# Layer 0 row gather: one tile in every 22nd group moves from the Pool queue's indirect DMA to single-row loads on the sync queue

A Trainium2 kernel in raw Bass, reviewed for correctness before it was run.

## The reference

~~~python
import numpy as np
import jax
import jax.numpy as jnp
def _softmax(x, axis=-1):
    return jax.nn.softmax(x, axis=axis)
def _gelu(x):
    return jax.nn.gelu(x, approximate=True)
def _silu(x):
    return jax.nn.silu(x)
def _sigmoid(x):
    return jax.nn.sigmoid(x)
def _layernorm(x, axis=-1, eps=1e-05):
    m = jnp.mean(x, axis=axis, keepdims=True)
    v = jnp.var(x, axis=axis, keepdims=True)
    return (x - m) / jnp.sqrt(v + eps)
def _scatter_add(tgt, idx, src, axis=0):
    return tgt.at[idx].add(src)
def _segment_sum(src, seg, n):
    return jax.ops.segment_sum(src, seg, n)
kernel_name = 'mk_gnn_resnorm_d2_gnn_r8_7e9587'
def setup_inputs(seed: int=0):
    np.random.seed(seed)
    _w = jnp.asarray
    def _rec_inputs():
        import jax
        import jax.numpy as jnp
        _gk = jax.random.key(seed)
        x = -0.0001006 + 1 * jax.random.normal(jax.random.fold_in(_gk, 1), (12500, 96), jnp.float32)
        _s = jax.random.randint(jax.random.fold_in(_gk, 2), (100000,), 0, 12500, jnp.int32)
        _d = jax.random.randint(jax.random.fold_in(_gk, 3), (100000,), 0, 12500, jnp.int32)
        _loop = jnp.arange(12500, dtype=jnp.int32)
        src = jnp.concatenate([_s, _d, _loop])
        dst = jnp.concatenate([_d, _s, _loop])
        _o = jnp.argsort(dst, stable=True)
        src = src[_o]
        dst = dst[_o]
        edge_attr_96 = 5.93493e-05 + 1.00006 * jax.random.normal(jax.random.fold_in(_gk, 12), (212500, 96), jnp.float32)
        return (x, src, dst, edge_attr_96)
    x, src, dst, edge_attr_96 = _rec_inputs()
    def _L0_gnn_setup():
        import jax, jax.numpy as jnp
        import numpy as np
        EPS = 1e-07
        BETA = 1.0
        key = jax.random.key(seed)
        k1, k2, k3, k4 = jax.random.split(key, 4)
        N, E, D_IN, D_OUT = (6250, 100000, 96, 96)
        feat = jax.random.normal(k1, (N, D_IN), dtype=jnp.float32)
        src = jax.random.randint(k2, (E,), 0, N, dtype=jnp.int32)
        dst = jax.random.randint(k3, (E,), 0, N, dtype=jnp.int32)
        W = jax.random.normal(k4, (D_IN, D_OUT), dtype=jnp.float32) / np.sqrt(D_IN)
        b = jnp.zeros((D_OUT,), dtype=jnp.float32)
        return {'feat': feat, 'src': src, 'dst': dst, 'W': W, 'b': b}
    _L0_gnn_all = _L0_gnn_setup()
    _L0_gnn_in = {k: v for k, v in _L0_gnn_all.items() if k in ('W', 'b')}
    del _L0_gnn_all
    def _L1_gnn_setup():
        import jax, jax.numpy as jnp
        import numpy as np
        N_NODES = 6250
        N_EDGES = 100000
        IN_DIM = 96
        NUM_HEADS = 8
        HEAD_DIM = IN_DIM // NUM_HEADS
        key = jax.random.key(seed)
        ks = jax.random.split(key, 11)
        s = 1.0 / np.sqrt(IN_DIM)
        return {'x': jax.random.normal(ks[0], (N_NODES, IN_DIM), dtype=jnp.float32), 'edge_index': jax.random.randint(ks[1], (2, N_EDGES), 0, N_NODES, dtype=jnp.int64), 'edge_attr': jax.random.normal(ks[2], (N_EDGES, IN_DIM), dtype=jnp.float32), 'Wq': jax.random.normal(ks[3], (IN_DIM, IN_DIM), dtype=jnp.float32) * s, 'bq': jax.random.normal(ks[4], (IN_DIM,), dtype=jnp.float32) * s, 'Wk': jax.random.normal(ks[5], (IN_DIM, IN_DIM), dtype=jnp.float32) * s, 'bk': jax.random.normal(ks[6], (IN_DIM,), dtype=jnp.float32) * s, 'We': jax.random.normal(ks[7], (IN_DIM, IN_DIM), dtype=jnp.float32) * s, 'be': jax.random.normal(ks[8], (IN_DIM,), dtype=jnp.float32) * s, 'Wv': jax.random.normal(ks[9], (IN_DIM, IN_DIM), dtype=jnp.float32) * s, 'bv': jax.random.normal(ks[10], (IN_DIM,), dtype=jnp.float32) * s}
    _L1_gnn_all = _L1_gnn_setup()
    _L1_gnn_in = {k: v for k, v in _L1_gnn_all.items() if k in ('Wq', 'bq', 'Wk', 'bk', 'We', 'be', 'Wv', 'bv')}
    del _L1_gnn_all
    return {'x': x, 'src': src, 'dst': dst, 'edge_attr_96': edge_attr_96, 'L0_gnn_W': _L0_gnn_in['W'], 'L0_gnn_b': _L0_gnn_in['b'], 'L1_gnn_Wq': _L1_gnn_in['Wq'], 'L1_gnn_bq': _L1_gnn_in['bq'], 'L1_gnn_Wk': _L1_gnn_in['Wk'], 'L1_gnn_bk': _L1_gnn_in['bk'], 'L1_gnn_We': _L1_gnn_in['We'], 'L1_gnn_be': _L1_gnn_in['be'], 'L1_gnn_Wv': _L1_gnn_in['Wv'], 'L1_gnn_bv': _L1_gnn_in['bv']}
def reference(x, src, dst, edge_attr_96, L0_gnn_W, L0_gnn_b, L1_gnn_Wq, L1_gnn_bq, L1_gnn_Wk, L1_gnn_bk, L1_gnn_We, L1_gnn_be, L1_gnn_Wv, L1_gnn_bv):
    import jax
    import jax.numpy as jnp
    def _L0_gnn_ref(feat, src, dst, W, b):
        import jax, jax.numpy as jnp
        import numpy as np
        EPS = 1e-07
        BETA = 1.0
        N = feat.shape[0]
        m = jax.nn.relu(feat[src]) + EPS
        logits = BETA * m
        seg_max = jax.ops.segment_max(logits, dst, num_segments=N)
        ex = jnp.exp(logits - seg_max[dst])
        denom = jax.ops.segment_sum(ex, dst, num_segments=N)
        a = ex / denom[dst]
        msg = jax.ops.segment_sum(a * m, dst, num_segments=N)
        feats = feat + msg
        return feats @ W + b
    def _L1_gnn_ref(x, edge_index, edge_attr, Wq, bq, Wk, bk, We, be, Wv, bv):
        import jax, jax.numpy as jnp
        import numpy as np
        N_NODES = 6250
        N_EDGES = 100000
        IN_DIM = 96
        NUM_HEADS = 8
        HEAD_DIM = IN_DIM // NUM_HEADS
        N = x.shape[0]
        H, D = (NUM_HEADS, HEAD_DIM)
        Q_h = (x @ Wq + bq).reshape(N, H, D)
        K_h = (x @ Wk + bk).reshape(N, H, D)
        V_h = (x @ Wv + bv).reshape(N, H, D)
        E = (edge_attr @ We + be).reshape(-1, H, D)
        src_idx = edge_index[0]
        dst_idx = edge_index[1]
        src = K_h[src_idx]
        dest = Q_h[dst_idx]
        score = src * dest / jnp.sqrt(jnp.asarray(D, x.dtype))
        score = score * E
        score = jnp.exp(jnp.clip(score.sum(-1, keepdims=True), -5.0, 5.0))
        msg = V_h[src_idx] * score
        wV = jax.ops.segment_sum(msg, dst_idx, num_segments=N)
        Z = jax.ops.segment_sum(score, dst_idx, num_segments=N)
        h_out = wV / (Z + 1e-06)
        return h_out.reshape(N, H * D)
    edge_index = jnp.stack([src, dst])
    x = _layernorm(x + _L0_gnn_ref(x, src, dst, L0_gnn_W, L0_gnn_b), axis=-1)
    x = _layernorm(x + _L1_gnn_ref(x, edge_index, edge_attr_96, L1_gnn_Wq, L1_gnn_bq, L1_gnn_Wk, L1_gnn_bk, L1_gnn_We, L1_gnn_be, L1_gnn_Wv, L1_gnn_bv), axis=-1)
    return x
_drawn_inputs = setup_inputs
def setup_inputs(seed=0):
    import zlib
    import numpy as np
    out = dict(_drawn_inputs(seed))
    spreads = {'L0_gnn_b': (0.0, 0.1)}
    factors = {}
    for name, (base, spread) in spreads.items():
        noise = np.random.default_rng([zlib.crc32(name.encode()), seed]).standard_normal(out[name].shape)
        drawn = base * np.exp(spread * noise) if base else spread * noise
        out[name] = jnp.asarray(drawn.astype(out[name].dtype))
    for name, factor in factors.items():
        out[name] = (out[name] * factor).astype(out[name].dtype)
    return out
~~~

## The kernel before

This version passed the check below.

Parts that the change does not touch are left out, as marked.

~~~python
from contextlib import ExitStack
import concourse.bass as bass
from concourse import mybir
from concourse.alu_op_type import AluOpType as ALU
FP32 = mybir.dt.float32
I32 = mybir.dt.int32
ACT = mybir.ActivationFunctionType
AX = mybir.AxisListType
DVE_ENGINE = mybir.EngineType.DVE
PE_ENGINE = mybir.EngineType.PE
POOL_ENGINE = mybir.EngineType.Pool
ACT_ENGINE = mybir.EngineType.Activation
SP_ENGINE = mybir.EngineType.SP
P = 128
NODES, EDGES, D, HEADS = 12500, 212500, 96, 8
HD = D // HEADS
NT = -(-NODES // P)
ET = -(-EDGES // P)
G = 4
NG = -(-ET // G)
TAIL_ROWS = -(-(EDGES - (ET - 1) * P) // 32) * 32
WIN = 64
CT = 4
CN = CT * P
NC = -(-NT // CT)
PER = -(-(CN * EDGES) // (NODES * G * P))
LAG = 4
RINGC = 4
RN = RINGC * CN
SW = RN + WIN
SLOTS = RINGC * CT
W0 = 2 * D
R0 = 8
R1 = 6
RO = 4
RE = 4
QA = 3
XP = 7
XN = NT // XP
W1 = D + HEADS
TINY = 1e-37
LIMIT = 64.0
EPS_MSG, EPS_LN, EPS_Z, CLIP = 1e-7, 1e-5, 1e-6, 5.0
def tiles_of_group(g):
    return min(G, ET - g * G)
def tiles_of_chunk(c):
    return min(CT, NT - c * CT)
def last_group(c):
    return min(PER * (c + 1) + LAG, NG - 1)
def build(nc, x, src_pt, dst_pt, first, ids, edge_t, w0, wqkv, we, out):
    ctx = ExitStack()
    with ctx:
        def sb(name, shape, dt=FP32):
            return ctx.enter_context(nc.sbuf_tensor(name, shape, dt))
        def ps(name, shape, dt=FP32):
            return ctx.enter_context(nc.psum_tensor(name, shape, dt))
        def sem(name):
            return ctx.enter_context(nc.semaphore(name))
        query = nc.dram_tensor("query", (NT * P + P, D), FP32, kind="Internal").ap()
        key_value = nc.dram_tensor("key_value", (NT * P, 2 * D), FP32, kind="Internal").ap()
        state0 = nc.dram_tensor("state0", (NT * P, 3 * D), FP32, kind="Internal").ap()
        state1 = nc.dram_tensor("state1", (NT * P, W1), FP32, kind="Internal").ap()
        projection = nc.dram_tensor("projection", (P, D), FP32, kind="Internal").ap()
        x1 = sb("x1", [P, NT, D])
        sums0 = sb("sums0", [P, SLOTS * W0])
        sums1 = sb("sums1", [W1, SW])
        rows = sb("rows", [P, R1, G, 2 * D])
        src_i = sb("src_i", [P, NG * G], I32)
        rel = sb("rel", [P, NG, G])
        lane = sb("lane", [P, NG, G])
        base = sb("base", [P, NG], I32)
        slot = sb("slot", [1, NG], I32)
        halves = sb("halves", [1, NG, 2], I32)
        done_to = sb("done_to", [P, (NG // PER + 2) * PER], I32)
        ahead = sb("ahead", [P, NG])
        ex = sb("ex", [P, 2, G, 2 * D])
        onehot = sb("onehot", [P, RO, G, P])
        onehot_t = sb("onehot_t", [P, 2, 2, P])
        ea = sb("ea", [D + 1, RE, G, P])
        qw = sb("qw", [P, RE, 2 * D])
        prod = sb("prod", [P, 2, G, D])
        score = sb("score", [P, 2, G, HEADS])
        vals = sb("vals", [P, 2, G, W1])
        merged = sb("merged", [P, CT, D])
        mt = sb("mt", [D + 1, CN])
        x1t = sb("x1t", [D + 1, CN])
        qkv = sb("qkv", [P, 2, CT, 3 * D])
        ys = sb("ys", [P, CT, D])
        outs = sb("outs", [P, 2, CT, D])
        bn = sb("bn", [P, CT, 6])
        mv = sb("mv", [P, CT, 2])
        inv = sb("inv", [P, CT])
        std = sb("std", [P, CT])
        zr = sb("zr", [P, CT, HEADS])
        iota_i = sb("iota_i", [P, P], I32)
        iota_w = sb("iota_w", [P, P])
        ident = sb("ident", [P, P])
# ... lines 98 to 106 left out
        gneg = sb("gneg", [P, 1])
        flag = sb("flag", [1, 1], I32)
        xr = rows[:, :, :, :].rearrange("p a b c -> p (a b c)")[:, 0:R0 * G * D].rearrange(
            "p (a b c) -> p a b c", b=G, c=D)
        dst_i = qkv[:, :, :, :].rearrange("p a b c -> p (a b c)")[:, 0:NG * G].bitcast(I32)
        line = qkv[0:1, :, :, :].rearrange("p a b c -> p (a b c)")
        e_ids = line[:, 0:2 * P].bitcast(I32)
        e_state, e_row, e_diff, e_query, e_proj, e_prod = (
            line[:, lo * D:hi * D] for lo, hi in ((3, 6), (6, 8), (8, 10), (10, 11), (11, 12), (12, 13)))
        onehot1 = onehot[:, :, :, :].rearrange("p a b c -> p (a b c)")[:, 0:RO * G * WIN].rearrange(
            "p (a b c) -> p a b c", b=G, c=WIN)
        banks = ps("banks", [P, 8, 512])
        ps_sum0 = [banks[:, b, 0:W0] for b in range(2)]
        ps_mt = banks[0:D, 2, :]
        ps_relu = [banks[:, 6 + b, 0:G * D].rearrange("p (a b) -> p a b", b=D) for b in range(2)]
        ps_y = banks[:, 2, 0:CT * D].rearrange("p (a b) -> p a b", b=D)
        ps_xt = banks[0:D, 3, :]
        ps_qkv = [banks[:, 4 + b, 0:3 * D] for b in range(2)]
        ps_misc = banks[:, 7, :]
        ps_e = [banks[:, b, 0:G * D] for b in range(2)]
        ps_q = [banks[:, 2 + b, 0:G * D] for b in range(2)]
        ps_t = banks[:, 4, 0:2 * P]
        ps_sum1 = [banks[0:W1, 5 + b, 0:WIN] for b in range(2)]
        ps_z = banks[:, 7, 0:CT * W1].rearrange("p (a b) -> p a b", b=W1)
        s_src = [sem(f"s_src{b}") for b in range(2)]
        s_dst = sem("s_dst")
        s_x = [sem(f"s_x{b}") for b in range(XP)]
        s_w = sem("s_w")
        s_const = sem("s_const")
        s_init = sem("s_init")
        s_dve = sem("s_dve")
        s_both = sem("s_both")
        s_flat = sem("s_flat")
        s_top = sem("s_top")
        s_spread = sem("s_spread")
        s_gneg = sem("s_gneg")
        s_flag = sem("s_flag")
        s_wi = sem("s_wi")
        s_row = [sem(f"s_row{r}") for r in range(R0)]
        s_relu = sem("s_relu")
        s_exp = sem("s_exp")
        s_p = sem("s_p")
        s_oh = sem("s_oh")
        s_sum = sem("s_sum")
        s_add = sem("s_add")
        s_zero = sem("s_zero")
        s_back0 = sem("s_back0")
        s_ma = sem("s_ma")
        s_msg = sem("s_msg")
        s_mtr = sem("s_mtr")
        s_mt = sem("s_mt")
        s_yx = sem("s_yx")
        s_y = sem("s_y")
        s_bn = sem("s_bn")
        s_ag = sem("s_ag")
        s_ve = sem("s_ve")
        s_var = sem("s_var")
        s_std = sem("s_std")
        s_norm = sem("s_norm")
        s_xtr = sem("s_xtr")
        s_x1t = sem("s_x1t")
        s_qkv = sem("s_qkv")
        s_ev = sem("s_ev")
        s_kvw = [sem(f"s_kvw{b}") for b in range(2)]
        s_pad = sem("s_pad")
        s_row1 = [sem(f"s_row1_{r}") for r in range(R1)]
        s_ea = [sem(f"s_ea{r}") for r in range(RE)]
        s_qw = [sem(f"s_qw{r}") for r in range(RE)]
# ... lines 175 to 219 left out
        s_pst = sem("s_pst")
        why = "first nodes of the groups are node numbers, and the ring's columns are below its length"
        def irregular(engine, kind):
            engine.wait_ge(s_flag, 1)
            return nc.values_load_multi_w_load_instructions(
                flag[0:1, 0:1], engines=[kind], min_val=0, max_val=1,
                skip_runtime_bounds_check_because="it is 0 or 1")[1][0]
        def group_values(kind, table, g, top):
            n = min(4, NG - g)
            return nc.values_load_multi_w_load_instructions(
                table[0:1, g:g + n], engines=[kind], min_val=0, max_val=top,
                skip_runtime_bounds_check_because=why)[1]
        def ring(c):
            return (c % RINGC) * CN
        def slots(c, n):
            lo = (c % RINGC) * CT * W0
            return sums0[:, lo:lo + n * W0].rearrange("p (k c) -> p k c", c=W0)
        block = ctx.enter_context(nc.Block())
        @block.sync
        def _(sp):
            def store_tables(c):
                b, n = c % 2, tiles_of_chunk(c)
                sp.wait_ge(s_ev, c * CT + n)
                lo, hi = c * CN, c * CN + n * P
                sp.dma_start(query[lo:hi, :].rearrange("(k p) c -> p k c", p=P),
                             qkv[:, b, 0:n, 0:D]).then_inc(s_kvw[b], 16)
                sp.dma_start(key_value[lo:hi, :].rearrange("(k p) c -> p k c", p=P),
                             qkv[:, b, 0:n, D:3 * D]).then_inc(s_kvw[b], 16)
            def store_out(c):
# ... lines 249 to 251 left out
            def tables_written():
                for b in range(2):
                    sp.wait_ge(s_kvw[b], 32 * ((NC + 1 - b) // 2))
            sp.dma_start(src_i[:, 0:R0 * G], src_pt[:, 0:R0 * G]).then_inc(s_src[0], 16)
            sp.dma_start(dst_i[:, :], dst_pt).then_inc(s_dst, 16)
            sp.dma_start(base[:, :], first.to_broadcast([P, NG])).then_inc(s_dst, 16)
            sp.dma_start(src_i[:, R0 * G:NG * G], src_pt[:, R0 * G:NG * G]).then_inc(s_src[1], 16)
            for b in range(XP):
                sp.dma_start(x1[:, b * XN:(b + 1) * XN, :], x[b * XN * P:(b + 1) * XN * P, :].rearrange(
# ... lines 261 to 264 left out
            sp.wait_ge(s_init, 1)
            sp.dma_start(query[NT * P:NT * P + P, :], zeros[:, 0:D]).then_inc(s_pad, 16)
            def edge_by_edge(gathers, s_edge, s_loaded, s_done, s_stored, state, new_state, before_tile=None):
                with sp.Fori(0, NG) as g:
                    for k in range(G):
                        t = g * G + k
                        sp.dma_start(e_ids, ids[bass.ds(t, 1), :]).then_inc(s_edge, 16)
                        sp.wait_ge(s_edge, g * (16 * G) + 16 * (k + 1))
                        sp.nop(nofuse=True)
                        if before_tile:
                            before_tile(g, k)
                        with sp.Fori(0, P) as u:
                            src, dst = (nc.values_load_multi_w_load_instructions(
                                e_ids[0:1, bass.ds(u + lo, 1)], engines=[SP_ENGINE], min_val=0, max_val=NT * P - 1,
                                skip_runtime_bounds_check_because="ids are node numbers")[1][0] for lo in (0, P))
                            rows_of = {"src": src, "dst": dst, "edge": u}
                            for to, table, which in gathers:
                                sp.dma_start(to, table[bass.ds(rows_of[which], 1), :]).then_inc(s_loaded, 16)
                            sp.wait_ge(s_done, g * (G * P) + u + (k * P + 1))
                            sp.nop(nofuse=True)
                            sp.dma_start(state[bass.ds(dst, 1), :], new_state).then_inc(s_stored, 16)
                            sp.wait_ge(s_stored, g * (16 * G * P) + u * 16 + (k * 16 * P + 16))
                            sp.nop(nofuse=True)
            with sp.If(1 - irregular(sp, SP_ENGINE)):
                def load_edges(g):
                    r, n = g % RE, tiles_of_group(g)
                    if g >= RE:
                        sp.wait_ge(s_ee, g - RE + 1)
                    sp.dma_start(ea[0:D, r, 0:n, :], edge_t[g].rearrange("c (k e) -> c k e", e=P)[:, 0:n, :]
                                 ).then_inc(s_ea[r], 16)
                def load_queries(g, node):
                    r = g % RE
                    if g >= RE:
                        sp.wait_ge(s_qe, g - RE + 1)
                    for half in range(2):
                        sp.dma_start(qw[half * WIN:(half + 1) * WIN, r, half * D:(half + 1) * D],
                                     query[bass.ds(node, WIN), :]).then_inc(s_qw[r], 16)
                for g in range(RE):
                    load_edges(g)
                for c in range(NC):
                    store_tables(c)
                sp.wait_ge(s_pad, 16)
                tables_written()
                for g in range(-QA, NG):
                    ahead_of = g + QA
                    if ahead_of < NG:
                        if ahead_of % 4 == 0:
                            nodes = group_values(SP_ENGINE, base, ahead_of, NT * P - 1)
                        load_queries(ahead_of, nodes[ahead_of % 4])
                    if g >= 0 and g + RE < NG:
                        load_edges(g + RE)
                    for c in range(NC):
                        if last_group(c) + 10 == g:
                            store_out(c)
                for c in range(NC):
                    if last_group(c) + 10 >= NG:
                        store_out(c)
                sp.nop(nofuse=True)
            with sp.If(irregular(sp, SP_ENGINE)):
                flat0 = state0.rearrange("(k p) c -> p k c", p=P)
                flat1 = state1.rearrange("(k p) c -> p k c", p=P)
                sp.dma_start(flat0, zeros[:, :].unsqueeze(1).to_broadcast([P, NT, 3 * D])).then_inc(s_prep, 16)
                sp.dma_start(flat1, zeros[:, 0:W1].unsqueeze(1).to_broadcast([P, NT, W1])).then_inc(s_prep, 16)
                sp.wait_ge(s_prep, 32)
                edge_by_edge([(e_row[:, 0:D], x, "src"), (e_state, state0, "dst")], s_eids, s_load, s_new,
                             s_store, state0, e_state)
                for c in range(NC):
                    lo, n = c * CN, tiles_of_chunk(c)
                    if c >= RINGC:
                        sp.wait_ge(s_zero, c - RINGC + 2)
                    sp.dma_start(slots(c, n), state0[lo:lo + n * P, D:3 * D].rearrange("(k p) c -> p k c", p=P)
                                 ).then_inc(s_back0, 16)
                    store_tables(c)
                tables_written()
                def project(g, k):
                    sp.dma_start(ea[0:D, 0, 0, :], edge_t[bass.ds(g, 1)].rearrange("a c n -> (a c) n")
                                 [:, k * P:(k + 1) * P]).then_inc(s_tin1, 16)
                    sp.wait_ge(s_pcp, g * G + (k + 1))
                    sp.nop(nofuse=True)
                    sp.dma_start(projection, prod[:, 0, 0, :]).then_inc(s_pst, 16)
                    sp.wait_ge(s_pst, g * (16 * G) + 16 * (k + 1))
                    sp.nop(nofuse=True)
                edge_by_edge([(e_row, key_value, "src"), (e_query, query, "dst"), (e_state[:, 0:W1], state1, "dst"),
                              (e_proj, projection, "edge")], s_eids1, s_load1, s_new1, s_store1, state1,
                             e_state[:, 0:W1], project)
                for c in range(NC):
                    lo, n = c * CN, tiles_of_chunk(c) * P
                    if c >= RINGC:
                        sp.wait_ge(s_zero1, c - RINGC + 2)
                    with nc.allow_non_contiguous_dma(reason="the ordered path turns its rows over"):
                        sp.dma_start(sums1[:, ring(c):ring(c) + n],
                                     state1[lo:lo + n, :].rearrange("n c -> c n")).then_inc(s_back1, 16)
                    store_out(c)
                sp.nop(nofuse=True)
            for b in range(2):
                sp.wait_ge(s_out[b], 16 * ((NC + 1 - b) // 2))
        @block.gpsimd
        def _(pool):
            pool.iota(iota_i[:, :], pattern=[[1, P]], base=0, channel_multiplier=0).then_inc(s_const, 1)
            pool.memset(ident[:, :], 1.0).then_inc(s_const, 1)
            pool.wait_ge(s_const, 2)
            pool.affine_select(out=ident[:, :], in_=ident[:, :], compare_op=ALU.is_equal, fill=0.0,
                               base=0, pattern=[[-1, P]], channel_multiplier=1).then_inc(s_const, 1)
            pool.iota(done_to[:, :], pattern=[[CN, NG // PER + 2], [0, PER]], base=-CN,
                      channel_multiplier=0).then_inc(s_const, 1)
            def gather(g, r, to, table, s):
                for u in range(tiles_of_group(g)):
                    n = TAIL_ROWS if g * G + u == ET - 1 else P
                    pool.indirect_dma_start(
                        out=to[0:n, r, u, :], out_offset=None, in_=table,
                        in_offset=bass.IndirectOffsetOnAxis(ap=src_i[0:n, g * G + u:g * G + u + 1], axis=0)
                    ).then_inc(s, 16)
            pool.wait_ge(s_src[0], 16)
            for g in range(R0):
                gather(g, g, xr, x, s_row[g])
            pool.wait_ge(s_src[1], 16)
            with pool.If(1 - irregular(pool, POOL_ENGINE)):
                for g in range(R0, NG):
                    pool.wait_ge(s_relu, g - R0 + 1)
                    gather(g, g % R0, xr, x, s_row[g % R0])
                for b in range(2):
                    pool.wait_ge(s_kvw[b], 32 * ((NC + 1 - b) // 2))
                for g in range(NG):
                    if g >= R1:
                        pool.wait_ge(s_vals, g - R1 + 1)
                    gather(g, g % R1, rows, key_value, s_row1[g % R1])
                pool.nop(nofuse=True)
        @block.tensor
        def _(pe):
            pe.wait_ge(s_const, 4)
            pe.wait_ge(s_both, 2)
            for j in range(2):
                last = nc.tensor.transpose(ps_misc[0:1, j * P:(j + 1) * P], both[:, j:j + 1], ident[:, :])
            last.then_inc(s_flat, 1)
            pe.wait_ge(s_top, 1)
            pe.wait_ge(s_init, 1)
            nc.tensor.matmul(ps_misc[:, 2 * P:2 * P + 1], ones[:, :], top1[:, 2:3], start=True,
                             stop=True).then_inc(s_spread, 1)
            pe.wait_ge(s_wi, 1)
            pe.wait_ge(s_w, 48)
            def turn_merged(c):
                pe.wait_ge(s_msg, c + 1)
                if c:
                    pe.wait_ge(s_yx, c)
                for u in range(tiles_of_chunk(c)):
                    last = nc.tensor.transpose(ps_mt[:, u * P:(u + 1) * P], merged[:, u, :], ident[:, :])
                last.then_inc(s_mtr, 1)
            def nodes_out(c):
                pe.wait_ge(s_mt, c + 1)
                for u in range(tiles_of_chunk(c)):
                    last = nc.tensor.matmul(ps_y[:, u, :], mt[:, u * P:(u + 1) * P], w0_sb[:, :], start=True, stop=True)
                last.then_inc(s_y, 1)
            def turn_nodes(c):
# ... lines 418 to 423 left out
            def project_nodes(c):
                pe.wait_ge(s_x1t, c + 1)
                for u in range(tiles_of_chunk(c)):
# ... lines 427 to 429 left out
                    nc.tensor.matmul(ps_qkv[k % 2], x1t[:, u * P:(u + 1) * P], wqkv_sb[:, :],
                                     start=True, stop=True).then_inc(s_qkv, 1)
            def turn_sums(c, n_added):
                pe.wait_ge(s_add1, n_added)
# ... lines 434 to 437 left out
                for u in range(tiles_of_chunk(c)):
                    lo = ring(c) + u * P
                    last = nc.tensor.transpose(ps_z[:, u, :], sums1[:, lo:lo + P], ident[0:W1, 0:W1])
                last.then_inc(s_z, 1)
            with pe.If(1 - irregular(pe, PE_ENGINE)):
                def sum_rows(g):
                    b, r, n = g % 2, g % RO, tiles_of_group(g)
                    pe.wait_ge(s_oh, g + 1)
                    pe.wait_ge(s_p, g + 1)
# ... lines 447 to 452 left out
                def node_stages(at):
                    for c in range(NC):
                        if last_group(c) + 1 == at:
                            turn_merged(c)
                        if last_group(c) + 3 == at:
                            nodes_out(c)
                        if last_group(c) + 7 == at:
                            turn_nodes(c)
                        if last_group(c) + 8 == at:
                            project_nodes(c)
                for g in range(NG):
# ... lines 464 to 467 left out
                pe.wait_ge(s_add, NG)
                pe.wait_ge(s_norm, NC)
                pe.wait_ge(s_x1t, NC)
                pe.wait_ge(s_ev, NT)
                def edge_products(g):
                    b, r = g % 2, g % RE
# ... lines 474 to 499 left out
                def sum_values(g):
                    b, n = g % 2, tiles_of_group(g)
                    pe.wait_ge(s_vals, g + 1)
                    if g >= 2:
# ... lines 504 to 512 left out
                for g in range(NG + 1):
# ... lines 514 to 518 left out
                    if g:
                        sum_values(g - 1)
                    for c in range(NC):
                        if last_group(c) + 3 == g:
                            turn_sums(c, last_group(c) + 1)
                for c in range(NC):
                    if last_group(c) + 3 > NG:
                        turn_sums(c, last_group(c) + 1)
                pe.nop(nofuse=True)
            with pe.If(irregular(pe, PE_ENGINE)):
                for c in range(NC):
                    turn_merged(c)
                    nodes_out(c)
                    turn_nodes(c)
                    project_nodes(c)
                with pe.Fori(0, NG * G) as t:
                    pe.wait_ge(s_tin1, t * 16 + 16)
                    nc.tensor.matmul(ps_e[0][:, 0:D], ea[:, 0, 0, :], we_sb[:, :], start=True,
                                     stop=True).then_inc(s_proj, 1)
                for c in range(NC):
                    pe.wait_ge(s_back1, 16 * (c + 1))
                    turn_sums(c, 0)
                pe.nop(nofuse=True)
        @block.scalar
        def _(act):
            def copy_merged(c):
                n = tiles_of_chunk(c) * P
                act.wait_ge(s_mtr, c + 1)
                if c:
                    act.wait_ge(s_y, c)
                nc.scalar.copy(mt[0:D, 0:n], ps_mt[:, 0:n]).then_inc(s_mt, 1)
            def root(c):
                n = tiles_of_chunk(c)
                act.wait_ge(s_var, c + 1)
                if c:
                    act.wait_ge(s_norm, c)
                nc.scalar.activation(std[:, 0:n], inv[:, 0:n], ACT.Sqrt).then_inc(s_std, 1)
            def copy_turned(c):
                n = tiles_of_chunk(c) * P
                act.wait_ge(s_xtr, c + 1)
                if c:
                    act.wait_ge(s_qkv, c * CT)
                nc.scalar.copy(x1t[0:D, 0:n], ps_xt[:, 0:n]).then_inc(s_x1t, 1)
            def copy_projected(c):
                if c >= 2:
                    act.wait_ge(s_kvw[c % 2], 32 * (c // 2))
                for u in range(tiles_of_chunk(c)):
                    k = c * CT + u
                    act.wait_ge(s_qkv, k + 1)
                    nc.scalar.copy(qkv[:, c % 2, u, :], ps_qkv[k % 2]).then_inc(s_ev, 1)
            def root1(c):
                n = tiles_of_chunk(c)
                act.wait_ge(s_var1, c + 1)
                nc.scalar.activation(std[:, 0:n], inv[:, 0:n], ACT.Sqrt).then_inc(s_std1, 1)
            with act.If(1 - irregular(act, ACT_ENGINE)):
                def relu_rows(g):
                    b, r, n = g % 2, g % R0, tiles_of_group(g)
                    act.wait_ge(s_row[r], 16 * G * (g // R0) + 16 * n)
                    if g >= 2:
                        act.wait_ge(s_p, g - 1)
                    nc.scalar.activation(ps_relu[b][:, 0:n, :], xr[:, r, 0:n, :], ACT.Relu).then_inc(s_relu, 1)
                def exp_rows(g):
                    b, n = g % 2, tiles_of_group(g)
                    act.wait_ge(s_relu, g + 1)
                    if g >= 2:
                        act.wait_ge(s_sum, g - 1)
                    nc.scalar.activation(ex[:, b, 0:n, 0:D], ps_relu[b][:, 0:n, :], ACT.Exp,
                                         bias=gneg[:, :]).then_inc(s_exp, 1)
                def node_stages(at):
                    for c in range(NC):
                        if last_group(c) + 2 == at:
                            copy_merged(c)
                        if last_group(c) + 4 == at:
                            root(c)
                        if last_group(c) + 7 == at:
                            copy_turned(c)
                        if last_group(c) + 8 == at:
                            copy_projected(c)
                act.wait_ge(s_gneg, 1)
                relu_rows(0)
                for g in range(NG):
                    if g + 1 < NG:
                        relu_rows(g + 1)
                    exp_rows(g)
                    node_stages(g - 2)
                for at in range(NG - 2, NG + 9):
                    node_stages(at)
                def copy_onehot(g):
                    act.wait_ge(s_tr1, g + 1)
                    if g >= 2:
                        act.wait_ge(s_qe, g - 1)
                    nc.scalar.copy(onehot_t[:, g % 2, :, :].rearrange("p a b -> p (a b)"), ps_t).then_inc(s_oht, 1)
                def exp_scores(g):
                    b, n = g % 2, tiles_of_group(g)
                    act.wait_ge(s_clip, g + 1)
                    if g >= 2:
                        act.wait_ge(s_sum1, g - 1)
                    nc.scalar.activation(vals[:, b, 0:n, D:W1], score[:, b, 0:n, :], ACT.Exp).then_inc(s_exp1, 1)
                copy_onehot(0)
                copy_onehot(1)
                for g in range(NG):
                    if g + 2 < NG:
                        copy_onehot(g + 2)
                    exp_scores(g)
                    for c in range(NC):
                        if last_group(c) + 6 == g:
                            root1(c)
                for c in range(NC):
                    if last_group(c) + 6 >= NG:
                        root1(c)
                act.nop(nofuse=True)
            with act.If(irregular(act, ACT_ENGINE)):
                with act.Fori(0, NG * G * P) as n:
                    act.wait_ge(s_diff, n + 1)
                    nc.scalar.activation(e_diff, e_diff, ACT.Exp).then_inc(s_eexp, 1)
                for c in range(NC):
                    copy_merged(c)
                    root(c)
                    copy_turned(c)
                    copy_projected(c)
                with act.Fori(0, NG * G) as t:
                    act.wait_ge(s_proj, t + 1)
                    nc.scalar.copy(prod[:, 0, 0, :], ps_e[0][:, 0:D]).then_inc(s_pcp, 1)
                    with act.Fori(0, P) as u:
                        act.wait_ge(s_clip1, t * P + u + 1)
                        nc.scalar.activation(e_prod[:, 0:HEADS], e_prod[:, 0:HEADS], ACT.Exp).then_inc(s_eexp1, 1)
                for c in range(NC):
                    root1(c)
                act.nop(nofuse=True)
        @block.vector
        def _(dve):
# ... lines 650 to 654 left out
            V = nc.vector
# ... lines 656 to 691 left out
            dve.wait_ge(s_init, 1)
            V.tensor_reduce(both[:, 1:2], lim[:, :], AX.X, ALU.max).then_inc(s_both, 1)
            def make_onehot0(g):
                n = tiles_of_group(g)
# ... lines 696 to 704 left out
            link(last)
            V.tensor_reduce(both[:, 0:1], xmax[:, :], AX.X, ALU.max).then_inc(s_both, 1)
            dve.wait_ge(s_w, 48)
            V.tensor_scalar(wqkv_sb[:, 0:D], wqkv_sb[:, 0:D], float(HD) ** -0.5, None, ALU.mult).then_inc(s_wi, 1)
            dve.wait_ge(s_flat, 1)
            link(V.tensor_reduce(top1[:, 0:2], ps_misc[0:1, 0:2 * P].rearrange("p (a b) -> p a b", b=P), AX.X, ALU.max))
            V.tensor_scalar(top1[:, 2:3], top1[:, 0:1], 0.0, -1.0, ALU.max, ALU.mult).then_inc(s_top, 1)
            link(V.tensor_scalar(top1[:, 3:4], top1[:, 0:1], LIMIT, None, ALU.is_gt))
            V.tensor_tensor(flag[:, :], top1[:, 3:4], top1[:, 1:2], ALU.max).then_inc(s_flag, 1)
            dve.wait_ge(s_spread, 1)
            V.tensor_copy(gneg[:, :], ps_misc[:, 2 * P:2 * P + 1]).then_inc(s_gneg, 1)
            def messages(c):
# ... lines 717 to 719 left out
                if c:
                    dve.wait_ge(s_mtr, c)
                V.tensor_scalar(to, total, TINY, None, ALU.max).then_inc(s_ma, 1)
                dve.wait_ge(s_ma, 3 * c + 1)
                V.reciprocal(to, to).then_inc(s_ma, 1)
                dve.wait_ge(s_ma, 3 * c + 2)
                V.tensor_tensor(to, to, weighted, ALU.mult).then_inc(s_ma, 1)
                dve.wait_ge(s_ma, 3 * c + 3)
                V.tensor_tensor(to, to, x1[:, c * CT:c * CT + n, :], ALU.add).then_inc(s_msg, 1)
                V.memset(slots(c, n), 0.0).then_inc(s_zero, 1)
            def node_stats(c):
# ... lines 731 to 743 left out
                dve.wait_ge(s_ag, c + 1)
                V.tensor_scalar(inv[:, 0:n], mv[:, 0:n, 1], EPS_LN, None, ALU.add).then_inc(s_ve, 1)
                dve.wait_ge(s_ve, c + 1)
                V.reciprocal(inv[:, 0:n], inv[:, 0:n]).then_inc(s_var, 1)
# ... lines 748 to 753 left out
            def quotients(c):
# ... lines 755 to 757 left out
                V.memset(sums1[:, o:o + n * P], 0.0).then_inc(s_zero1, 1)
                V.tensor_scalar(zr[:, 0:n, :], ps_z[:, 0:n, D:W1], EPS_Z, None, ALU.add).then_inc(s_zr, 1)
                dve.wait_ge(s_zr, 2 * c + 1)
                V.reciprocal(zr[:, 0:n, :], zr[:, 0:n, :]).then_inc(s_zr, 1)
# ... lines 762 to 767 left out
            def out_stats(c):
# ... lines 769 to 777 left out
                dve.wait_ge(s_ag1, c + 1)
                V.tensor_scalar(inv[:, 0:n], mv[:, 0:n, 1], EPS_LN, None, ALU.add).then_inc(s_ve1, 1)
                dve.wait_ge(s_ve1, c + 1)
                V.reciprocal(inv[:, 0:n], inv[:, 0:n]).then_inc(s_var1, 1)
# ... lines 782 to 789 left out
            with dve.If(1 - irregular(dve, DVE_ENGINE)):
# ... lines 791 to 835 left out
                def key_products(g):
                    b, r, n = g % 2, g % R1, tiles_of_group(g)
                    dve.wait_ge(s_row1[r], 16 * G * (g // R1) + 16 * n)
                    dve.wait_ge(s_qe, g + 1)
                    V.tensor_tensor(prod[:, b, 0:n, :], rows[:, r, 0:n, 0:D],
# ... lines 841 to 871 left out
                def fold_ring1(c):
                    dve.wait_ge(s_add1, last_group(c) + 1)
                    link(V.tensor_tensor(sums1[:, 0:WIN], sums1[:, 0:WIN], sums1[:, RN:SW], ALU.add))
                    V.memset(sums1[:, RN:SW], 0.0).then_inc(s_fold1, 1)
# ... lines 876 to 885 left out
                dve.wait_ge(s_sum, NG)
                dve.wait_ge(s_norm, NC)
                make_onehot1(0)
                make_onehot1(1)
# ... lines 890 to 911 left out
            with dve.If(irregular(dve, DVE_ENGINE)):
                top, weight, weighted = (e_state[:, k * D:(k + 1) * D] for k in range(3))
                m = e_row[:, 0:D]
                with dve.Fori(0, NG * G * P) as n:
                    dve.wait_ge(s_load, n * 32 + 32)
                    V.tensor_scalar(m, m, 0.0, EPS_MSG, ALU.max, ALU.add).then_inc(s_one, 1)
                    dve.wait_ge(s_one, n * 5 + 1)
                    V.tensor_tensor(e_prod, top, m, ALU.max).then_inc(s_one, 1)
                    dve.wait_ge(s_one, n * 5 + 2)
                    V.tensor_tensor(e_diff[:, 0:D], top, e_prod, ALU.subtract).then_inc(s_one, 1)
# ... lines 922 to 932 left out
                for c in range(NC):
# ... lines 934 to 936 left out
                    node_norm(c)
                dve.wait_ge(s_norm, NC)
                e_score = e_prod[:, 0:HEADS]
                total = e_state[:, D:W1]
                with dve.Fori(0, NG * G * P) as n:
# ... lines 942 to 947 left out
                    dve.wait_ge(s_one1, n * 5 + 3)
                    V.tensor_scalar(e_score, e_score, -CLIP, CLIP, ALU.max, ALU.min).then_inc(s_clip1, 1)
                    dve.wait_ge(s_eexp1, n + 1)
                    V.tensor_tensor(e_row[:, D:2 * D].rearrange("p (h d) -> p h d", d=HD),
# ... lines 952 to 963 left out
def kernel(x, src, dst, edge_attr_96, L0_gnn_W, L0_gnn_b, L1_gnn_Wq, L1_gnn_bq, L1_gnn_Wk, L1_gnn_bk,
# ... lines 965 to 989 left out
    aps = [nc.dram_tensor(k, v.shape, mybir.dt.from_np(v.dtype), kind="ExternalInput").ap()
           for k, v in arrays.items()]
    out = nc.dram_tensor("out", (P, NT, D), FP32, kind="ExternalOutput").ap()
# ... lines 993 to 996 left out
~~~

## The change

The layer 0 loop is fed by indirect gathers on the Pool queue, while the sync queue has little to do in that phase. The change takes the last tile of every 22nd group from group 25 on, 18 tiles in all, and loads its 128 rows with register-addressed DMAs from the sync queue into a two-slot buffer `single`. Their node numbers are fetched once into `single_i`. ScalarE then applies Relu to the three gathered tiles and the separate tile, and raises `s_relu` once per group as before. The stores of the query and key/value tables are interleaved with these loads in the sync queue.

~~~diff
--- before.py
+++ after.py
@@ -37,8 +37,11 @@
 QA = 3
 XP = 7
 XN = NT // XP
 W1 = D + HEADS
+ROW_FIRST, ROW_STEP = 25, 22
+ROW_TILES = max(0, (NG - 2 - ROW_FIRST) // ROW_STEP + 1)
+ROW_LOAD = 4
 TINY = 1e-37
 LIMIT = 64.0
 EPS_MSG, EPS_LN, EPS_Z, CLIP = 1e-7, 1e-5, 1e-6, 5.0
 def tiles_of_group(g):
@@ -46,8 +49,14 @@
 def tiles_of_chunk(c):
     return min(CT, NT - c * CT)
 def last_group(c):
     return min(PER * (c + 1) + LAG, NG - 1)
+def row_tile(g):
+    if g < ROW_FIRST or (g - ROW_FIRST) % ROW_STEP or (g - ROW_FIRST) // ROW_STEP >= ROW_TILES:
+        return None
+    return (g - ROW_FIRST) // ROW_STEP
+def gathered(g):
+    return G - 1 if row_tile(g) is not None else tiles_of_group(g)
 def build(nc, x, src_pt, dst_pt, first, ids, edge_t, w0, wqkv, we, out):
     ctx = ExitStack()
     with ctx:
         def sb(name, shape, dt=FP32):
@@ -65,8 +74,10 @@
         sums0 = sb("sums0", [P, SLOTS * W0])
         sums1 = sb("sums1", [W1, SW])
         rows = sb("rows", [P, R1, G, 2 * D])
         src_i = sb("src_i", [P, NG * G], I32)
+        single = sb("single", [P, 2, D])
+        single_i = sb("single_i", [1, ROW_TILES + 1, P], I32)
         rel = sb("rel", [P, NG, G])
         lane = sb("lane", [P, NG, G])
         base = sb("base", [P, NG], I32)
         slot = sb("slot", [1, NG], I32)
@@ -142,8 +153,10 @@
         s_gneg = sem("s_gneg")
         s_flag = sem("s_flag")
         s_wi = sem("s_wi")
         s_row = [sem(f"s_row{r}") for r in range(R0)]
+        s_single_i = sem("s_single_i")
+        s_single = [sem(f"s_single{b}") for b in range(2)]
         s_relu = sem("s_relu")
         s_exp = sem("s_exp")
         s_p = sem("s_p")
         s_oh = sem("s_oh")
@@ -298,12 +311,35 @@
                         sp.wait_ge(s_qe, g - RE + 1)
                     for half in range(2):
                         sp.dma_start(qw[half * WIN:(half + 1) * WIN, r, half * D:(half + 1) * D],
                                      query[bass.ds(node, WIN), :]).then_inc(s_qw[r], 16)
+                def load_single_rows(g):
+                    i = row_tile(g)
+                    if i >= 2:
+                        sp.wait_ge(s_relu, g - 2 * ROW_STEP + 1)
+                    for lo in range(0, P, ROW_LOAD):
+                        nodes = nc.values_load_multi_w_load_instructions(
+                            single_i[0:1, i, lo:lo + ROW_LOAD], engines=[SP_ENGINE], min_val=0, max_val=NT * P - 1,
+                            skip_runtime_bounds_check_because="ids are node numbers")[1]
+                        for k in range(ROW_LOAD):
+                            sp.dma_start(single[lo + k:lo + k + 1, i % 2, :], x[bass.ds(nodes[k], 1), :]
+                                         ).then_inc(s_single[i % 2], 16)
+                for i in range(ROW_TILES):
+                    t = (ROW_FIRST + i * ROW_STEP) * G + G - 1
+                    sp.dma_start(single_i[0:1, i, :], ids[t:t + 1, 0:P]).then_inc(s_single_i, 16)
                 for g in range(RE):
                     load_edges(g)
-                for c in range(NC):
-                    store_tables(c)
+                sp.wait_ge(s_single_i, 16 * ROW_TILES)
+                sp.nop(nofuse=True)
+                for g in range(NG):
+                    if row_tile(g) is not None:
+                        load_single_rows(g)
+                    for c in range(NC):
+                        if last_group(c) + 8 == g + ROW_STEP:
+                            store_tables(c)
+                for c in range(NC):
+                    if last_group(c) + 8 - ROW_STEP >= NG:
+                        store_tables(c)
                 sp.wait_ge(s_pad, 16)
                 tables_written()
                 for g in range(-QA, NG):
                     ahead_of = g + QA
@@ -366,29 +402,29 @@
             pool.affine_select(out=ident[:, :], in_=ident[:, :], compare_op=ALU.is_equal, fill=0.0,
                                base=0, pattern=[[-1, P]], channel_multiplier=1).then_inc(s_const, 1)
             pool.iota(done_to[:, :], pattern=[[CN, NG // PER + 2], [0, PER]], base=-CN,
                       channel_multiplier=0).then_inc(s_const, 1)
-            def gather(g, r, to, table, s):
-                for u in range(tiles_of_group(g)):
+            def gather(g, r, n_tiles, to, table, s):
+                for u in range(n_tiles):
                     n = TAIL_ROWS if g * G + u == ET - 1 else P
                     pool.indirect_dma_start(
                         out=to[0:n, r, u, :], out_offset=None, in_=table,
                         in_offset=bass.IndirectOffsetOnAxis(ap=src_i[0:n, g * G + u:g * G + u + 1], axis=0)
                     ).then_inc(s, 16)
             pool.wait_ge(s_src[0], 16)
             for g in range(R0):
-                gather(g, g, xr, x, s_row[g])
+                gather(g, g, gathered(g), xr, x, s_row[g])
             pool.wait_ge(s_src[1], 16)
             with pool.If(1 - irregular(pool, POOL_ENGINE)):
                 for g in range(R0, NG):
                     pool.wait_ge(s_relu, g - R0 + 1)
-                    gather(g, g % R0, xr, x, s_row[g % R0])
+                    gather(g, g % R0, gathered(g), xr, x, s_row[g % R0])
                 for b in range(2):
                     pool.wait_ge(s_kvw[b], 32 * ((NC + 1 - b) // 2))
                 for g in range(NG):
                     if g >= R1:
                         pool.wait_ge(s_vals, g - R1 + 1)
-                    gather(g, g % R1, rows, key_value, s_row1[g % R1])
+                    gather(g, g % R1, tiles_of_group(g), rows, key_value, s_row1[g % R1])
                 pool.nop(nofuse=True)
         @block.tensor
         def _(pe):
             pe.wait_ge(s_const, 4)
@@ -571,13 +607,17 @@
                 act.wait_ge(s_var1, c + 1)
                 nc.scalar.activation(std[:, 0:n], inv[:, 0:n], ACT.Sqrt).then_inc(s_std1, 1)
             with act.If(1 - irregular(act, ACT_ENGINE)):
                 def relu_rows(g):
-                    b, r, n = g % 2, g % R0, tiles_of_group(g)
-                    act.wait_ge(s_row[r], 16 * G * (g // R0) + 16 * n)
+                    b, r, n, i = g % 2, g % R0, gathered(g), row_tile(g)
+                    act.wait_ge(s_row[r], 16 * sum(gathered(k) for k in range(r, g + 1, R0)))
                     if g >= 2:
                         act.wait_ge(s_p, g - 1)
-                    nc.scalar.activation(ps_relu[b][:, 0:n, :], xr[:, r, 0:n, :], ACT.Relu).then_inc(s_relu, 1)
+                    last = nc.scalar.activation(ps_relu[b][:, 0:n, :], xr[:, r, 0:n, :], ACT.Relu)
+                    if i is not None:
+                        act.wait_ge(s_single[i % 2], 16 * P * (i // 2 + 1))
+                        last = nc.scalar.activation(ps_relu[b][:, n, :], single[:, i % 2, :], ACT.Relu)
+                    last.then_inc(s_relu, 1)
                 def exp_rows(g):
                     b, n = g % 2, tiles_of_group(g)
                     act.wait_ge(s_relu, g + 1)
                     if g >= 2:
~~~

## The check

The check is the build for the chip, then a run in the instruction-level simulator with its race detector on. The run must end, and the outputs must be finite and agree with the reference within bounds. The ways it can end:

A. it passes
B. a data race: two accesses to the same memory (SBUF, PSUM or DRAM) that nothing orders, a PSUM bank conflict among them
C. a semaphore race: a wait that different increments can meet, or an increment or clear that is not ordered with a wait and can change what the wait sees
D. deadlock or hang: instructions wait on each other for ever, whether the build finds the cycle, the simulator stops, or the run times out
E. NaN or inf turns up in an output or on the way
F. wrong values: finite, but they differ from the reference by more than the check allows
G. a read of memory that was never written or still holds another tile's data, or an access out of bounds
H. the build refuses the kernel: no space, an operand or instruction that the hardware rules do not allow, or a check of the builder such as low-precision accumulation
I. the chip stops the program with an error

## The review, before the run

**Constants.** NT = 98, ET = 1661, NG = 416, NC = 25 and PER = 17. So `last_group(0)` is 21 and `last_group(1)` is 38. ROW_TILES = 389 // 22 + 1 = 18, at groups 25, 47, …, 399. All of these groups are full, so the missing tile is always index 3.

**Space and shapes.** `single` takes 768 B per partition and `single_i` takes 19·128·4 = 9728 B. The visible tensors total roughly 175 KiB, below the usable ≈208 KiB. `single_i[0:1, i, lo:lo + ROW_LOAD]` is a `[1, 4]` load like the one in `group_values`. The 19th row of `single_i` is never read.

**Indices.** `ids[t:t + 1, 0:P]` is the source half of the row that the ordered path reads as `src`. Row p of `single` therefore matches lane p of the tile, assuming the usual `src_pt` layout.

**`s_single_i`.** There are 18 increments of 16, and the wait is for 288, the full total. Safe.

**`s_row`.** Group 25 uses slot 1 with 4+4+4+3 = 15 gathers, and the wait is for 240. The sum in `relu_rows` uses the same `gathered` as Pool. Safe.

**`s_single`.** Each tile adds 128·16 = 2048, and the wait is `16 * P * (i // 2 + 1)`. Tile i+2 is issued only after `s_relu` reaches that of tile i's group, so no later increment can meet an earlier wait. The same wait protects the slot from being overwritten.

**`ps_relu`.** Both activations write one bank from one in-order engine. Only the second increments `s_relu`, and DVE's turn on that bank comes after it. The stale fourth tile of `xr` is not read. Safe.

**Order of the sync queue: the place that deserves least trust.** The new loop runs `load_single_rows(g)` at position g, and `store_tables(c)` where `last_group(c) + 8 == g + ROW_STEP`, that is at g = last_group(c) − 14.
- For c = 0 the position is 21 + 8 − 22 = 7.
- For c = 1 it is 24.
- The first row load is at position 25, after both stores.

`store_tables(0)` begins with `sp.wait_ge(s_ev, c * CT + n)`, a wait for 4. The only increments of `s_ev` come from `copy_projected` on ScalarE. `copy_projected(0)` runs in `node_stages(29)`, which the loop calls as `node_stages(g - 2)` at g = 31, after `relu_rows(32)`.

ScalarE must first pass `relu_rows(25)`, called at g = 24. That call now holds `act.wait_ge(s_single[i % 2], 16 * P * (i // 2 + 1))`, a wait for `s_single[0]` ≥ 2048. Only `load_single_rows(25)` supplies those increments, and it sits behind the blocked store in the same in-order sync stream.

The cycle is therefore closed: SP at position 7 waits for `s_ev`, ScalarE before group 25 waits for `s_single[0]`, and the rows are queued behind SP's wait. No other queue loads `single`.

The sign explains it. Position g in this loop belongs to ScalarE's time of about g − 22, because the loads run ahead. A store needed at time last_group + 8 therefore belongs at position last_group + 8 + 22. The condition puts it 22 positions early instead of late. The tail loop repeats the same sign, so it stores nothing: 415 + 8 − 22 = 401 < 416.

**Could the path be avoided?** Only if `flag` selects the ordered branch. That needs a maximum above 64 or an irregular group layout, and normal inputs with random sorted edges should give neither.

**Anything earlier?** Groups 0 to 24 run as in the earlier version, except that SP has loaded `single_i`. No race or unwritten read shows before the stall. Pool stops too, at `pool.wait_ge(s_relu, g - R0 + 1)`, and PE and DVE starve.

Chances: A 3%, B 2%, C 1%, D 90%, E 0.5%, F 1%, G 0.5%, H 1.5%, I 0.5%.

Forecast: D

## The result

The version deadlocked.

~~~text
DeadlockException: Deadlock detected!
simulate(): machine quiescent with 8 timeline(s) still parked — deadlock:
  core 0 I-103: parked on SemWait { wait: SyncWait { sync_type: semaphore, id: 155, ant_name: Some("s_ev"), wait_mode: sem_ge_imm, wait_value: Some(4), wait_reg: None }, receive_overhead_ns: 0 }
  core 0 I-22897: parked on SemWait { wait: SyncWait { sync_type: semaphore, id: 132, ant_name: Some("s_relu"), wait_mode: sem_ge_imm, wait_value: Some(26), wait_reg: None }, receive_overhead_ns: 8 }
  core 0 I-33405: parked on SemWait { wait: SyncWait { sync_type: semaphore, id: 134, ant_name: Some("s_p"), wait_mode: sem_ge_imm, wait_value: Some(25), wait_reg: None }, receive_overhead_ns: 12 }
  core 0 I-46653: parked on SemWait { wait: SyncWait { sync_type: semaphore, id: 130, ant_name: Some("s_single0"), wait_mode: sem_ge_imm, wait_value: Some(2048), wait_reg: None }, receive_overhead_ns: 8 }
  core 0 I-46655: parked on DeviceAcquire { device: Engine { engine: Activation, component: WAIT_STAGE }, role: OTHER, parts: DeviceParts { mask: 65535, mode: 0 } }
  core 0 I-53168: parked on SemWait { wait: SyncWait { sync_type: semaphore, id: 133, ant_name: Some("s_exp"), wait_mode: sem_ge_imm, wait_value: Some(25), wait_reg: None }, receive_overhead_ns: 7 }
  core 0 I-53170: parked on DeviceAcquire { device: Engine { engine: DVE, component: WAIT_STAGE }, role: OTHER, parts: DeviceParts { mask: 65535, mode: 0 } }
  core 0 I-53172: parked on DeviceAcquire { device: Engine { engine: DVE, component: WAIT_STAGE }, role: OTHER, parts: DeviceParts { mask: 65535, mode: 0 } }
  Core 0: ACT waits for SP, SP waits for ACT.
  The program has branches, so an instruction said to be still to come may never run.
  Core 0: ACT is stuck at I-46653 (Activation, kernel.py:618): s_single0 (Sem130) is 0 and must be >= 2048. SP I-121 (DMACopy, kernel.py:324) would add 16, but comes 6 instructions after I-103, where SP is stuck; 1151 more instructions would add to it.
  Core 0: SP is stuck at I-103 (DMACopy, kernel.py:257): s_ev (Sem155) is 0 and must be >= 4. ACT I-46706 (TensorCopy, kernel.py:604) would add 1, but comes 36 instructions after I-46653, where ACT is stuck; 195 more instructions would add to it.
  Core 0: DVE is stuck at I-53168 (TensorScalarPtr, kernel.py:834): s_exp (Sem133) is 24 and must be >= 25. ACT I-46656 (Activation, kernel.py:625) would add 1, but comes 2 instructions after I-46653, where ACT is stuck; 391 more instructions would add to it.
[cut]
~~~

## The repair

A later version passed the same check. Against the failing version:

~~~diff
--- before.py
+++ after.py
@@ -328,22 +328,22 @@
                     sp.dma_start(single_i[0:1, i, :], ids[t:t + 1, 0:P]).then_inc(s_single_i, 16)
                 for g in range(RE):
                     load_edges(g)
                 sp.wait_ge(s_single_i, 16 * ROW_TILES)
                 sp.nop(nofuse=True)
                 for g in range(NG):
                     if row_tile(g) is not None:
                         load_single_rows(g)
                     for c in range(NC):
-                        if last_group(c) + 8 == g + ROW_STEP:
+                        if last_group(c) + 30 == g:
                             store_tables(c)
                 for c in range(NC):
-                    if last_group(c) + 8 - ROW_STEP >= NG:
+                    if last_group(c) + 30 >= NG:
                         store_tables(c)
                 sp.wait_ge(s_pad, 16)
                 tables_written()
                 for g in range(-QA, NG):
                     ahead_of = g + QA
                     if ahead_of < NG:
                         if ahead_of % 4 == 0:
                             nodes = group_values(SP_ENGINE, base, ahead_of, NT * P - 1)
                         load_queries(ahead_of, nodes[ahead_of % 4])
~~~

## Why

**Where each engine stood.** On the sync queue (SP), the new loop visits positions g = 0 to 415. At each position it issues `load_single_rows(g)` if that group has a row tile. It then runs `store_tables(c)` where `last_group(c) + 8 == g + ROW_STEP`. PER is 17, so `last_group(0)` is 21 and store 0 falls at 21 + 8 − 22 = 7. Store 1 falls at 24. The first row loads are at position 25, later in SP's stream than both stores.

On ScalarE (ACT), `relu_rows(25)` is called in trip 24 of the main loop, ahead of `exp_rows(24)`. `copy_projected(0)` needs `at` = 29. The loop calls `node_stages(g - 2)`, so it runs in trip 31, after `relu_rows(32)`.

**The cycle.** SP reaches store 0 and stops at `sp.wait_ge(s_ev, c * CT + n)`, a wait for 4. Only `copy_projected` raises `s_ev`, and it lies ahead of ACT. ACT stops in `relu_rows(25)` at `act.wait_ge(s_single[i % 2], 16 * P * (i // 2 + 1))`, which is 16·128·1 = 2048. The DMAs that raise `s_single[0]` lie behind SP's stop.

The tool names both ends: "s_single0 (Sem130) is 0 and must be >= 2048" and "s_ev (Sem155) is 0 and must be >= 4". It places SP's first increment 6 instructions after I-103, and ACT's first increment 36 instructions after I-46653.

**The other engines starve.** ACT has raised `s_relu` for groups 0 to 24 and `s_exp` for groups 0 to 23. DVE therefore sees `s_exp` at 24 and needs 25. The wait for `s_p` ≥ 25 matches `sum_rows(24)` on PE. The wait for `s_relu` ≥ 26 matches Pool's gather of group 33.

**Why the position is wrong.** Before ACT projects chunk c, in trip `last_group(c) + 10` or, for chunks 23 and 24, after the main loop, it must have the row tile of every group up to `last_group(c) + 11`. SP places the store at `last_group(c) − 14`. That leaves 25 positions whose row loads are trapped behind the store. Row tiles come every 22 groups, so the trap is not special to chunk 0: it holds for every chunk from 0 to 23. Chunk 24's store is at 401, past the last row tile at 399.

In the earlier version ACT took nothing from SP in this stretch except completed table stores. Issuing the stores as one run was therefore harmless.

**The repair.** It changes the two conditions, and both are needed. `last_group(c) + 30 == g` equals +8 + 22, so store 0 moves to position 51, behind the row loads of groups 25 and 47. For chunks 0 to 21 the store now comes at least 19 positions after the last row load that ACT needs to reach `copy_projected(c)`; the later stores come after the whole loop.

The opposite direction also holds. `copy_projected(c)` waits for store c−2, which is at about `last_group(c) − 4`. A row load at position g waits at most for `s_relu` of group g − 44, so no load that precedes a store depends on that store.

The tail condition must move with the first. Stores 22, 23 and 24 now fall beyond 415 and are issued by `last_group(c) + 30 >= NG`. With the old tail test they would never be issued, and `tables_written()` would wait for ever (not run).

This cures the cycle by reordering the queue; no wait or count was relaxed. The repair contains no other change, and the version with it passed.

**Not settled.** The evidence does not show whether 30 is the best offset. By the waits, any offset from 11 up to well past 30 breaks this cycle (not run).

## On a chip

The chip would hang too: SP and ACT would each wait on a semaphore that only the other's later instructions raise. This rests on the code's order and on the Trainium skill, "DMA: Bandwidth & Descriptors", which says that a DMA's semaphore wait is held on the issuing sequencer before dispatch. "Debugging Trainium Hangs" lists unsatisfiable semaphore waits as a cause of kernel hangs; no chip run is shown.

## The review in hindsight

The review was right. The deciding step was to turn the store condition into positions, "For c = 0 the position is 21 + 8 − 22 = 7", and to compare it with the first row load at 25. It then followed `s_ev` back to `copy_projected(0)` and found `relu_rows(25)` in the way. The tool reports the same two semaphores with the same values, 4 and 2048.

It also noticed that the tail loop stores nothing, since 401 < 416, which confirms the sign from a second line.

Two sentences are loose. "Groups 0 to 24 run as in the earlier version" is not quite so. ACT calls `relu_rows(25)` before `exp_rows(24)`, so group 24 had its Relu but not its Exp, which is why the tool shows `s_exp` at 24.

"Position g in this loop belongs to ScalarE's time of about g − 22" is not fixed by any wait. The load's own wait, `sp.wait_ge(s_relu, g - 2 * ROW_STEP + 1)`, lets it run up to about 44 groups ahead. Neither changes the forecast.

## What to carry to other kernels

When a queue that only consumed an engine's results starts to feed that engine as well, its waits and its loads share one in-order stream. For each wait, list what the producing engine must first receive from this queue, and check that every such load stands earlier in the same stream. When work runs ahead by a lag, put real numbers for the first trip into the position formula, because a wrong sign moves an item early instead of late. If items move past the end of the main loop, change the tail condition with it.
